# Strip turn reworked: adjacency transposes moved to a later chunk of the projection, and the two halves of t turned by PE transpose and added on the Vector engine

A Trainium2 kernel in raw Bass, reviewed for correctness before it was run.

## The reference

~~~python
import numpy as np
import jax
import jax.numpy as jnp
def _softmax(x, axis=-1):
    return jax.nn.softmax(x, axis=axis)
def _gelu(x):
    return jax.nn.gelu(x, approximate=True)
def _silu(x):
    return jax.nn.silu(x)
def _sigmoid(x):
    return jax.nn.sigmoid(x)
def _layernorm(x, axis=-1, eps=1e-05):
    m = jnp.mean(x, axis=axis, keepdims=True)
    v = jnp.var(x, axis=axis, keepdims=True)
    return (x - m) / jnp.sqrt(v + eps)
def _scatter_add(tgt, idx, src, axis=0):
    return tgt.at[idx].add(src)
def _segment_sum(src, seg, n):
    return jax.ops.segment_sum(src, seg, n)
kernel_name = 'mk_adj_preln_d1_adj_r2_5b83a6'
def setup_inputs(seed: int=0):
    np.random.seed(seed)
    _w = jnp.asarray
    def _rec_inputs():
        import jax
        import jax.numpy as jnp
        _gk = jax.random.key(seed)
        x = 0.0001732 + 1 * jax.random.normal(jax.random.fold_in(_gk, 1), (5120, 64), jnp.float32)
        _a = jax.random.bernoulli(jax.random.fold_in(_gk, 2), 0.000390625, (5120, 5120))
        _af = _a.astype(jnp.float32)
        _af = _af * jax.random.uniform(jax.random.fold_in(_gk, 3), (5120, 5120), jnp.float32, 0.05, 0.02)
        adj = _af
        return (x, adj)
    x, adj = _rec_inputs()
    def _L0_gnn_setup():
        import jax, jax.numpy as jnp
        import numpy as np
        N_USERS = 2048
        N_ITEMS = 3072
        EMB = 64
        LN_EPS = 1e-05
        key = jax.random.key(seed)
        ks = jax.random.split(key, 10)
        N = N_USERS + N_ITEMS
        ego = jax.random.normal(ks[0], (N, EMB), jnp.float32)
        adj = (jax.random.uniform(ks[1], (N, N), jnp.float32) < 0.01).astype(jnp.float32) * 0.02
        xav = float(np.sqrt(6.0 / (EMB + EMB)))
        W_u = jax.random.uniform(ks[2], (EMB, EMB), jnp.float32, -xav, xav)
        W_i = jax.random.uniform(ks[3], (EMB, EMB), jnp.float32, -xav, xav)
        diag_u = jax.random.uniform(ks[4], (N_USERS,), jnp.float32, 0.99, 1.01)
        diag_i = jax.random.uniform(ks[5], (N_ITEMS,), jnp.float32, 0.99, 1.01)
        par_u = jax.random.uniform(ks[6], (2,), jnp.float32, 0.0, 0.99)
        par_i = jax.random.uniform(ks[7], (2,), jnp.float32, 0.0, 0.99)
        ln_gamma = jnp.ones((EMB,), jnp.float32)
        ln_beta = jnp.zeros((EMB,), jnp.float32)
        return {'ego_embeddings': ego, 'adj': adj, 'W_u': W_u, 'diag_u': diag_u, 'par_u': par_u, 'W_i': W_i, 'diag_i': diag_i, 'par_i': par_i, 'ln_gamma': ln_gamma, 'ln_beta': ln_beta}
    _L0_gnn_all = _L0_gnn_setup()
    _L0_gnn_in = {k: v for k, v in _L0_gnn_all.items() if k in ('W_u', 'diag_u', 'par_u', 'W_i', 'diag_i', 'par_i', 'ln_gamma', 'ln_beta')}
    del _L0_gnn_all
    return {'x': x, 'adj': adj, 'L0_gnn_W_u': _L0_gnn_in['W_u'], 'L0_gnn_diag_u': _L0_gnn_in['diag_u'], 'L0_gnn_par_u': _L0_gnn_in['par_u'], 'L0_gnn_W_i': _L0_gnn_in['W_i'], 'L0_gnn_diag_i': _L0_gnn_in['diag_i'], 'L0_gnn_par_i': _L0_gnn_in['par_i'], 'L0_gnn_ln_gamma': _L0_gnn_in['ln_gamma'], 'L0_gnn_ln_beta': _L0_gnn_in['ln_beta']}
def reference(x, adj, L0_gnn_W_u, L0_gnn_diag_u, L0_gnn_par_u, L0_gnn_W_i, L0_gnn_diag_i, L0_gnn_par_i, L0_gnn_ln_gamma, L0_gnn_ln_beta):
    import jax
    import jax.numpy as jnp
    def _L0_gnn_ref(ego_embeddings, adj, W_u, diag_u, par_u, W_i, diag_i, par_i, ln_gamma, ln_beta):
        import jax, jax.numpy as jnp
        import numpy as np
        N_USERS = 2048
        N_ITEMS = 3072
        EMB = 64
        LN_EPS = 1e-05
        nu = diag_u.shape[0]
        res = ego_embeddings
        ego_u = ego_embeddings[:nu]
        ego_i = ego_embeddings[nu:]
        u = par_u[0] * par_u[1] * (diag_u[:, None] * ego_u @ W_u) + ego_u
        i = par_i[0] * par_i[1] * (diag_i[:, None] * ego_i @ W_i) + ego_i
        e = jnp.concatenate([u, i], axis=0)
        h = adj @ (adj.T @ e)
        mu = jnp.mean(h, axis=-1, keepdims=True)
        var = jnp.var(h, axis=-1, keepdims=True)
        out = (h - mu) * jax.lax.rsqrt(var + LN_EPS) * ln_gamma + ln_beta + res
        return out
    h = jnp.maximum(_layernorm(x, axis=-1), 0.0)
    x = x + _L0_gnn_ref(h, adj, L0_gnn_W_u, L0_gnn_diag_u, L0_gnn_par_u, L0_gnn_W_i, L0_gnn_diag_i, L0_gnn_par_i, L0_gnn_ln_gamma, L0_gnn_ln_beta)
    return x
_drawn_inputs = setup_inputs
def setup_inputs(seed=0):
    import zlib
    import numpy as np
    out = dict(_drawn_inputs(seed))
    spreads = {'L0_gnn_ln_gamma': (1.0, 0.2), 'L0_gnn_ln_beta': (0.0, 0.1)}
    factors = {'L0_gnn_diag_u': 8.0, 'L0_gnn_W_i': 4.257, 'L0_gnn_diag_i': 8.0}
    for name, (base, spread) in spreads.items():
        noise = np.random.default_rng([zlib.crc32(name.encode()), seed]).standard_normal(out[name].shape)
        drawn = base * np.exp(spread * noise) if base else spread * noise
        out[name] = jnp.asarray(drawn.astype(out[name].dtype))
    for name, factor in factors.items():
        out[name] = (out[name] * factor).astype(out[name].dtype)
    return out
~~~

## The kernel before

This version passed the check below.

~~~python
import numpy as np
import concourse.bass as bass
from concourse import mybir
from contextlib import ExitStack
FP32 = mybir.dt.float32
ALU = mybir.AluOpType
ACT = mybir.ActivationFunctionType
AX = mybir.AxisListType
P = 128
N = 5120
D = 64
USERS = 2048
EPS = 1e-5
TILES = N // P
USER_TILES = USERS // P
ITEM_TILES = TILES - USER_TILES
CHUNK = 8
CHUNKS = TILES // CHUNK
W = 256
KB = W // P
STRIPS = N // W
PAIRS = STRIPS // 2
HALF = CHUNK // 2 * P
TURN = 16
Q = 32
QUADS = P // Q
PE_CHUNK = 0
BATCH = 2
BATCHES = (CHUNKS - 1) // BATCH
BATCH_COLS = BATCH * CHUNK * P
COPIES = [(u, a) for a in range(QUADS) for u in range(QUADS)]
POOL_COPIES, ACT_COPIES, DVE_COPIES = COPIES[0:2], COPIES[2:9], COPIES[9:16]
GROUP = 512 // P
GROUPS = CHUNK * KB // GROUP
USES = 1 + GROUPS
assert USES % 2 == 1
def gnn_kernel(nc, x, adj, w_u, diag_u, par_u, w_i, diag_i, par_i, gamma, beta, out, resid_dram):
    def rows_of(t, c):
        lo, hi = c * CHUNK, (c + 1) * CHUNK
        if hi <= USER_TILES:
            return t[0:USERS, :].rearrange("(p r) m -> p r m", r=USER_TILES)[:, lo:hi, :]
        lo, hi = lo - USER_TILES, hi - USER_TILES
        return t[USERS:N, :].rearrange("(p r) m -> p r m", r=ITEM_TILES)[:, lo:hi, :]
    adj_rows = [rows_of(adj, c) for c in range(CHUNKS)]
    x_rows = [rows_of(x, c) for c in range(CHUNKS)]
    out_rows = [rows_of(out, c) for c in range(CHUNKS)]
    resid_rows = [rows_of(resid_dram, c) for c in range(CHUNKS)]
    ctx = ExitStack()
    with ctx:
        def sb(name, shape):
            return ctx.enter_context(nc.sbuf_tensor(name, shape, FP32))
        def sem(name):
            return ctx.enter_context(nc.semaphore(name))
        a_in = sb("a_in", [P, 2 * CHUNKS, CHUNK, W])
        at_pe = sb("at_pe", [P, 2, KB, CHUNK * P])
        at_batch = sb("at_batch", [P, 2, BATCHES, KB, BATCH_COLS])
        moved = sb("moved", [P, BATCHES, KB * BATCH_COLS])
        e_sb = sb("e_sb", [P, TILES, D])
        tT_sb = sb("tT_sb", [P, W])
        t_sb = sb("t_sb", [P, KB, D])
        ident = sb("ident", [P, P])
        fold = sb("fold", [P, D])
        center = sb("center", [P, P])
        gamma_sb = sb("gamma_sb", [P, D])
        eps_sb = sb("eps_sb", [P, 1])
        zero_sb = sb("zero_sb", [P, 1])
        first = at_batch[:, 1, :, :, :].rearrange("p g k n -> p (g k n)")
        first_e = e_sb[:, :, :].rearrange("p r d -> p (r d)")
        last_ = a_in[:, 0:CHUNKS, :, :].rearrange("p s r m -> p (s r m)")
        def cut(base, at, *shape):
            n = int(np.prod(shape))
            v = base[:, at:at + n]
            if len(shape) == 2:
                v = v.rearrange("p (a b) -> p a b", b=shape[1])
            return v
        at = 0
        resid = cut(first, at, TILES, D); at += TILES * D
        h_sb = cut(first, at, TILES, D); at += TILES * D
        hT_sb = cut(first, at, 2, 512); at += 2 * 512
        sq0 = cut(first_e, 0, CHUNKS, 512)
        w2_u = cut(first, at, P); at += P
        w2_i = cut(first, at, P); at += P
        diag_sb = cut(first, at, TILES); at += TILES
        par_sb = cut(first, at, 4); at += 4
        par2_sb = cut(first, at, 2); at += 2
        beta_sb = cut(first, at, D); at += D
        sum0 = cut(first, at, TILES); at += TILES
        var0 = cut(first, at, TILES); at += TILES
        std0 = cut(first, at, TILES); at += TILES
        assert at <= BATCHES * KB * BATCH_COLS
        at = 0
        yT = cut(last_, at, CHUNKS, 512); at += CHUNKS * 512
        sq1 = cut(moved[:, 0, :], 0, CHUNKS, 512)
        y_sb = cut(last_, at, TILES, D); at += TILES * D
        var1 = cut(last_, at, CHUNKS, CHUNK); at += TILES
        std1 = cut(last_, at, CHUNKS, CHUNK); at += TILES
        resid1 = cut(last_, at, TILES, D); at += TILES * D
        assert at <= CHUNKS * CHUNK * W
        acc = ctx.enter_context(nc.psum_tensor("acc", [P, CHUNKS, 512], FP32))
        t_ps = ctx.enter_context(nc.psum_tensor("t_ps", [P, 512], FP32))
        turn = ctx.enter_context(nc.psum_tensor("turn", [P, 2, 512], FP32))
        x_landed = [sem(f"x_landed{c}") for c in range(CHUNKS)]
        small_landed = sem("small_landed")
        a_landed = [sem(f"a_landed{s}") for s in range(2 * CHUNKS)]
        consts_made = sem("consts_made")
        w2_zeroed = sem("w2_zeroed")
        pool_order = sem("pool_order")
        dve_order = sem("dve_order")
        act_order = sem("act_order")
        centered0 = sem("centered0")
        squared0 = sem("squared0")
        var0_made = sem("var0_made")
        std0_made = sem("std0_made")
        h_made = sem("h_made")
        h_transposed = sem("h_transposed")
        hT_copied = sem("hT_copied")
        hw_made = sem("hw_made")
        e_made = sem("e_made")
        resid_made = sem("resid_made")
        resid_parked = sem("resid_parked")
        resid_landed = [sem(f"resid_landed{c}") for c in range(CHUNKS)]
        projected = [[sem(f"projected{b}_{c}") for c in range(CHUNKS)] for b in range(2)]
        batch_moved = [[sem(f"batch_moved{b}_{g}") for g in range(BATCHES)] for b in range(2)]
        transposed = [[sem(f"transposed{b}_{g}") for g in range(BATCHES)] for b in range(2)]
        tT_copied = sem("tT_copied")
        turn_filled = sem("turn_filled")
        turn_emptied = sem("turn_emptied")
        applied = [sem(f"applied{b}") for b in range(2)]
        acc_final = sem("acc_final")
        yT_copied = sem("yT_copied")
        y_centered = sem("y_centered")
        squared1 = sem("squared1")
        var1_made = sem("var1_made")
        std1_made = sem("std1_made")
        y_scaled = sem("y_scaled")
        y_made = sem("y_made")
        out_stored = sem("out_stored")
        def quadrant_copy(b, g, u, a):
            slot = b * CHUNKS + 1 + g * BATCH
            src = a_in[u * Q:(u + 1) * Q, slot:slot + BATCH, :, :].rearrange(
                "p c r (k g i) -> p k (c r) g i", k=KB, g=QUADS)
            dst = moved[a * Q:(a + 1) * Q, g, :].rearrange("p (k r g i) -> p k r g i", k=KB, g=QUADS, i=Q)
            return dst[:, :, :, u, :], src[:, :, :, a, :]
        def wait_batch(engine, i, b, g, peeled):
            if not (peeled and b == 0):
                engine.wait_ge(transposed[1 - b][g], (i + b) * TURN)
            for c in range(1 + g * BATCH, 1 + (g + 1) * BATCH):
                engine.wait_ge(a_landed[b * CHUNKS + c], (i + 1) * TURN)
        with nc.Block() as block:
            @block.sync
            def _(sp):
                for c in range(CHUNKS):
                    sp.dma_start(resid[:, c * CHUNK:(c + 1) * CHUNK, :], x_rows[c]).then_inc(x_landed[c], 16)
                def load(b, c, column):
                    slot = b * CHUNKS + c
                    sp.dma_start(a_in[:, slot, :, :], adj_rows[c][:, :, bass.ds(column, W)])\
                        .then_inc(a_landed[slot], 16)
                for b in range(2):
                    for c in range(CHUNKS):
                        load(b, c, b * W)
                for c in range(CHUNKS):
                    sp.wait_ge(resid_made, c + 1)
                    sp.dma_start(resid_rows[c], resid[:, c * CHUNK:(c + 1) * CHUNK, :]).then_inc(resid_parked, 16)
                with sp.Fori(1, PAIRS) as i:
                    for b in range(2):
                        for c in range(CHUNKS):
                            if c != PE_CHUNK:
                                sp.wait_ge(batch_moved[b][(c - 1) // BATCH], i * TURN)
                            sp.wait_ge(projected[b][c], i * TURN)
                            load(b, c, (i * 2 + b) * W)
                sp.wait_ge(acc_final, 1)
                for c in range(CHUNKS):
                    sp.dma_start(resid1[:, c * CHUNK:(c + 1) * CHUNK, :], resid_rows[c]).then_inc(resid_landed[c], 16)
                for c in range(CHUNKS):
                    sp.wait_ge(y_made, c + 1)
                    sp.dma_start(out_rows[c], y_sb[:, c * CHUNK:(c + 1) * CHUNK, :]).then_inc(out_stored, 16)
                sp.wait_ge(out_stored, 16 * CHUNKS)
            @block.gpsimd
            def _(pool):
                g = nc.gpsimd
                g.memset(ident[:, :], 0.0).then_inc(pool_order, 1)
                g.memset(fold[:, :], 0.0).then_inc(pool_order, 1)
                g.memset(center[:, :], 0.0).then_inc(pool_order, 1)
                g.memset(w2_u, 0.0).then_inc(w2_zeroed, 1)
                g.memset(w2_i, 0.0).then_inc(w2_zeroed, 1)
                g.memset(eps_sb[:, :], EPS).then_inc(consts_made, 1)
                g.memset(zero_sb[:, :], 0.0).then_inc(pool_order, 1)
                pool.wait_ge(pool_order, 4)
                g.memset(center[0:D, 0:D], -1.0 / D).then_inc(pool_order, 1)
                g.memset(center[D:P, D:P], -1.0 / D).then_inc(pool_order, 1)
                pool.wait_ge(pool_order, 6)
                g.affine_select(out=ident[:, :], in_=ident[:, :], compare_op=ALU.not_equal, fill=1.0,
                                base=0, pattern=[[-1, P]], channel_multiplier=1).then_inc(consts_made, 1)
                g.affine_select(out=fold[:, :], in_=fold[:, :], compare_op=ALU.not_equal, fill=1.0,
                                base=0, pattern=[[-1, D]], channel_multiplier=1).then_inc(pool_order, 1)
                pool.wait_ge(pool_order, 7)
                g.affine_select(out=fold[:, :], in_=fold[:, :], compare_op=ALU.not_equal, fill=1.0,
                                base=-D, pattern=[[-1, D]], channel_multiplier=1).then_inc(consts_made, 1)
                g.affine_select(out=center[:, :], in_=center[:, :], compare_op=ALU.not_equal, fill=1.0 - 1.0 / D,
                                base=0, pattern=[[-1, P]], channel_multiplier=1).then_inc(consts_made, 1)
                def move_pair(i, peeled):
                    for b in range(2):
                        for g in range(BATCHES):
                            wait_batch(pool, i, b, g, peeled)
                            for n, (u, a) in enumerate(POOL_COPIES):
                                dst, src = quadrant_copy(b, g, u, a)
                                if n == 0:
                                    zero = zero_sb[u * Q:(u + 1) * Q, :].unsqueeze(2).unsqueeze(3).to_broadcast(
                                        [Q, KB, BATCH * CHUNK, Q])
                                    nc.gpsimd.tensor_tensor(dst, src, zero, ALU.subtract)\
                                        .then_inc(batch_moved[b][g], 1)
                                else:
                                    nc.gpsimd.tensor_copy(dst, src).then_inc(batch_moved[b][g], 1)
                for c in range(CHUNKS):
                    r = resid[:, c * CHUNK:(c + 1) * CHUNK, :]
                    pool.wait_ge(h_made, c + 1)
                    nc.gpsimd.tensor_tensor(r, r, h_sb[:, c * CHUNK:(c + 1) * CHUNK, :], ALU.add).then_inc(pool_order, 1)
                pool.wait_ge(small_landed, 16 * 10)
                for c in range(CHUNKS):
                    r = resid[:, c * CHUNK:(c + 1) * CHUNK, :]
                    pool.wait_ge(pool_order, 8 + c)
                    nc.gpsimd.tensor_tensor(r, r, beta_sb.unsqueeze(1).to_broadcast([P, CHUNK, D]), ALU.add)\
                        .then_inc(resid_made, 1)
                pool.wait_ge(consts_made, 4)
                pool.wait_ge(resid_made, CHUNKS)
                move_pair(0, True)
                with pool.Fori(1, PAIRS) as i:
                    move_pair(i, False)
                for g in range(BATCHES):
                    pool.wait_ge(batch_moved[1][g], PAIRS * TURN)
                for c in range(CHUNKS):
                    y = y_sb[:, c * CHUNK:(c + 1) * CHUNK, :]
                    pool.wait_ge(resid_landed[c], 16)
                    pool.wait_ge(y_scaled, c + 1)
                    nc.gpsimd.tensor_tensor(y, y, resid1[:, c * CHUNK:(c + 1) * CHUNK, :], ALU.add).then_inc(y_made, 1)
            @block.scalar
            def _(act):
                s = nc.scalar
                act.dma_start(diag_sb[:, 0:USER_TILES], diag_u.rearrange("(p r) -> p r", p=P)).then_inc(small_landed, 16)
                act.dma_start(diag_sb[:, USER_TILES:TILES], diag_i.rearrange("(p r) -> p r", p=P)).then_inc(small_landed, 16)
                act.dma_start(par_sb[:, 0:2], par_u.unsqueeze(0).to_broadcast([P, 2])).then_inc(small_landed, 16)
                act.dma_start(par_sb[:, 2:4], par_i.unsqueeze(0).to_broadcast([P, 2])).then_inc(small_landed, 16)
                act.dma_start(gamma_sb[:, :], gamma.unsqueeze(0).to_broadcast([P, D])).then_inc(small_landed, 16)
                act.dma_start(beta_sb, beta.unsqueeze(0).to_broadcast([P, D])).then_inc(small_landed, 16)
                act.wait_ge(w2_zeroed, 2)
                act.dma_start(w2_u[0:D, 0:D], w_u).then_inc(small_landed, 16)
                act.dma_start(w2_u[D:P, D:P], w_u).then_inc(small_landed, 16)
                act.dma_start(w2_i[0:D, 0:D], w_i).then_inc(small_landed, 16)
                act.dma_start(w2_i[D:P, D:P], w_i).then_inc(small_landed, 16)
                act.wait_ge(consts_made, 4)
                for c in range(CHUNKS):
                    act.wait_ge(centered0, c + 1)
                    s.activation(sq0[:, c, :], h_sb[:, c * CHUNK:(c + 1) * CHUNK, :].rearrange("p r d -> p (r d)"),
                                 ACT.Square).then_inc(squared0, 1)
                for c in range(CHUNKS):
                    act.wait_ge(var0_made, c + 1)
                    s.activation(std0[:, c * CHUNK:(c + 1) * CHUNK], var0[:, c * CHUNK:(c + 1) * CHUNK],
                                 ACT.Sqrt, scale=1.0 / D, bias=eps_sb[:, 0:1]).then_inc(std0_made, 1)
                for c in range(CHUNKS):
                    act.wait_ge(h_transposed, c + 1)
                    if c >= 2:
                        act.wait_ge(hw_made, c - 1)
                    s.copy(hT_sb[:, c % 2, :], turn[:, 0, :]).then_inc(hT_copied, 1)
                def take_t(st):
                    act.wait_ge(turn_filled, st * USES)
                    s.copy(t_sb[:, :, :].rearrange("p k d -> p (k d)"), turn[:, 0, 0:KB * D]).then_inc(turn_emptied, 1)
                def pair(i, peeled):
                    for b in range(2):
                        st = i * 2 + b
                        if not (peeled and b == 0):
                            take_t(st)
                        for n in range(GROUPS):
                            act.wait_ge(turn_filled, st * USES + 1 + n)
                            s.copy(at_pe[:, b, :, :].rearrange("p k n -> p (k n)")[:, n * 512:(n + 1) * 512],
                                   turn[:, (1 + n) % 2, :]).then_inc(turn_emptied, 1)
                        for g in range(BATCHES):
                            wait_batch(act, i, b, g, peeled)
                            for u, a in ACT_COPIES:
                                dst, src = quadrant_copy(b, g, u, a)
                                s.copy(dst, src).then_inc(batch_moved[b][g], 1)
                pair(0, True)
                with act.Fori(1, PAIRS) as i:
                    pair(i, False)
                take_t(STRIPS)
                def copy_yT(c):
                    act.wait_ge(acc_final, c + 1)
                    s.copy(yT[:, c, :], acc[:, c, :]).then_inc(yT_copied, 1)
                copy_yT(0)
                copy_yT(1)
                for c in range(CHUNKS):
                    act.wait_ge(y_centered, c + 1)
                    s.activation(sq1[:, c, :], acc[:, c, :], ACT.Square).then_inc(squared1, 1)
                    if c + 2 < CHUNKS:
                        copy_yT(c + 2)
                    act.wait_ge(var1_made, c + 1)
                    s.activation(std1[:, c, :], var1[:, c, :], ACT.Sqrt, scale=1.0 / D,
                                 bias=eps_sb[:, 0:1]).then_inc(std1_made, 1)
            @block.vector
            def _(dve):
                v = nc.vector
                done = [0]
                def ordered(ins):
                    done[0] += 1
                    ins.then_inc(dve_order, 1)
                    dve.wait_ge(dve_order, done[0])
                def tiles(t, c):
                    return t[:, c * CHUNK:(c + 1) * CHUNK, :]
                def per_tile(t, c):
                    return t[:, c * CHUNK:(c + 1) * CHUNK].unsqueeze(2).to_broadcast([P, CHUNK, D])
                for c in range(CHUNKS):
                    dve.wait_ge(x_landed[c], 16)
                    sums = sum0[:, c * CHUNK:(c + 1) * CHUNK]
                    ordered(v.reduce_sum(sums, tiles(resid, c), AX.X))
                    ordered(v.tensor_scalar(sums, sums, 1.0 / D, None, ALU.mult))
                    v.tensor_tensor(tiles(h_sb, c), tiles(resid, c), per_tile(sum0, c), ALU.subtract)\
                        .then_inc(centered0, 1)
                for c in range(CHUNKS):
                    dve.wait_ge(squared0, c + 1)
                    v.reduce_sum(var0[:, c * CHUNK:(c + 1) * CHUNK],
                                 sq0[:, c, :].rearrange("p (r d) -> p r d", d=D), AX.X).then_inc(var0_made, 1)
                dve.wait_ge(small_landed, 16 * 10)
                for j, (lo, hi) in enumerate(((0, USER_TILES), (USER_TILES, TILES))):
                    ordered(v.tensor_tensor(par2_sb[:, j:j + 1], par_sb[:, 2 * j:2 * j + 1],
                                            par_sb[:, 2 * j + 1:2 * j + 2], ALU.mult))
                    ordered(v.tensor_scalar(diag_sb[:, lo:hi], diag_sb[:, lo:hi], par2_sb[:, j:j + 1], None, ALU.mult))
                for c in range(CHUNKS):
                    dve.wait_ge(std0_made, c + 1)
                    r = std0[:, c * CHUNK:(c + 1) * CHUNK]
                    ordered(v.reciprocal(r, r))
                    v.scalar_tensor_tensor(out=tiles(h_sb, c), in0=tiles(h_sb, c), scalar=0.0,
                                           in1=per_tile(std0, c), op0=ALU.max, op1=ALU.mult).then_inc(h_made, 1)
                for c in range(CHUNKS):
                    dve.wait_ge(hw_made, c + 1)
                    ordered(v.tensor_tensor(tiles(e_sb, c), acc[:, c, :].rearrange("p (r d) -> p r d", d=D),
                                            per_tile(diag_sb, c), ALU.mult))
                    v.tensor_tensor(tiles(e_sb, c), tiles(e_sb, c), tiles(h_sb, c), ALU.add).then_inc(e_made, 1)
                def copy_batch(i, b, g, peeled=False):
                    wait_batch(dve, i, b, g, peeled)
                    for u, a in DVE_COPIES:
                        dst, src = quadrant_copy(b, g, u, a)
                        v.tensor_copy(dst, src).then_inc(batch_moved[b][g], 1)
                def transpose_batch(i, b, g):
                    dve.wait_ge(batch_moved[b][g], (i + 1) * TURN)
                    v.transpose(at_batch[:, b, g, :, :].rearrange("p k n -> p (k n)"), moved[:, g, :])\
                        .then_inc(transposed[b][g], TURN)
                def pair(i, peeled):
                    for b in range(2):
                        copy_batch(i, b, 0, peeled)
                        if peeled and b == 1:
                            dve.wait_ge(resid_parked, 16 * CHUNKS)
                        if not (peeled and b == 0):
                            transpose_batch(i + b - 1, 1 - b, 1)
                        copy_batch(i, b, 1, peeled)
                        dve.wait_ge(projected[b][CHUNKS - 1], (i + 1) * TURN)
                        v.tensor_copy(tT_sb[:, :], t_ps[:, 0:W]).then_inc(tT_copied, 1)
                        if not peeled:
                            dve.wait_ge(applied[b], i * TURN)
                        transpose_batch(i, b, 0)
                pair(0, True)
                with dve.Fori(1, PAIRS) as i:
                    pair(i, False)
                transpose_batch(PAIRS - 1, 1, 1)
                def by_half(t, c):
                    return tiles(t, c).rearrange("p (h r) d -> p r h d", h=2)
                for c in range(CHUNKS):
                    dve.wait_ge(squared1, c + 1)
                    v.reduce_sum(var1[:, c, :], sq1[:, c, :].rearrange("p (r d) -> p r d", d=D), AX.X)\
                        .then_inc(var1_made, 1)
                    dve.wait_ge(std1_made, c + 1)
                    ordered(v.reciprocal(std1[:, c, :], std1[:, c, :]))
                    rstd = std1[:, c, :].unsqueeze(2).to_broadcast([P, CHUNK, D])
                    ys = sq1[:, c, :].rearrange("p (r d) -> p r d", d=D)
                    ordered(v.tensor_tensor(ys, acc[:, c, :].rearrange("p (r d) -> p r d", d=D), rstd, ALU.mult))
                    v.tensor_tensor(by_half(y_sb, c), ys.rearrange("p (r h) d -> p r h d", h=2),
                                    gamma_sb[:, :].unsqueeze(1).unsqueeze(1).to_broadcast([P, CHUNK // 2, 2, D]),
                                    ALU.mult).then_inc(y_scaled, 1)
            @block.tensor
            def _(pe):
                t = nc.tensor
                pe.wait_ge(consts_made, 4)
                pe.wait_ge(small_landed, 16 * 10)
                for c in range(CHUNKS):
                    pe.wait_ge(h_made, c + 1)
                    if c:
                        pe.wait_ge(hT_copied, c)
                    for j in range(CHUNK // 2):
                        pairs = h_sb[:, c * CHUNK + 2 * j:c * CHUNK + 2 * j + 2, :].rearrange("p r d -> p (r d)")
                        ins = t.transpose(turn[:, 0, j * P:(j + 1) * P], pairs, ident[:, :])
                    ins.then_inc(h_transposed, 1)
                    pe.wait_ge(hT_copied, c + 1)
                    w2 = w2_u if c * CHUNK < USER_TILES else w2_i
                    for j in range(CHUNK // 2):
                        ins = t.matmul(acc[:, c, j * P:(j + 1) * P], hT_sb[:, c % 2, j * P:(j + 1) * P], w2,
                                       start=True, stop=True)
                    ins.then_inc(hw_made, 1)
                def fill_turn(st, slot, n, first_strip):
                    use = 1 + n
                    if use >= 2 and not (first_strip and use == 2):
                        pe.wait_ge(turn_emptied, st * USES + use - 2)
                    for j in range(GROUP):
                        r, k = (n * GROUP + j) % CHUNK, (n * GROUP + j) // CHUNK
                        ins = t.transpose(turn[:, use % 2, j * P:(j + 1) * P],
                                          a_in[:, slot, r, k * P:(k + 1) * P], ident[:, :])
                    ins.then_inc(turn_filled, 1)
                def project(st, i, b, first_strip=False):
                    for c in range(CHUNKS):
                        slot = b * CHUNKS + c
                        pe.wait_ge(a_landed[slot], (i + 1) * TURN)
                        if first_strip:
                            pe.wait_ge(e_made, c + 1)
                        for r in range(CHUNK):
                            if c == PE_CHUNK and r % 2 == 0:
                                fill_turn(st, slot, r // 2, first_strip)
                            o = (r % 2) * D
                            ins = t.matmul(t_ps[o:o + D, 0:W], e_sb[:, c * CHUNK + r, :], a_in[:, slot, r, :],
                                           start=(c == 0 and r < 2), stop=(c == CHUNKS - 1 and r >= CHUNK - 2))
                        ins.then_inc(projected[b][c], TURN)
                def turn_t(st):
                    pe.wait_ge(tT_copied, st + 1)
                    pe.wait_ge(turn_emptied, (st + 1) * USES - 1)
                    for k in range(KB):
                        ins = t.matmul(turn[:, 0, k * D:(k + 1) * D], tT_sb[:, k * P:(k + 1) * P], fold[:, :],
                                       start=True, stop=True)
                    ins.then_inc(turn_filled, 1)
                def apply(st, i, b, begin=False, end=False):
                    pe.wait_ge(turn_emptied, (st + 1) * USES)
                    for c in range(CHUNKS):
                        g, n = divmod(c - 1, BATCH)
                        if c != PE_CHUNK and n == 0:
                            pe.wait_ge(transposed[b][g], (i + 1) * TURN)
                        for k in range(KB):
                            for hf in range(2):
                                if c == PE_CHUNK:
                                    rows = at_pe[:, b, k, hf * HALF:(hf + 1) * HALF]
                                else:
                                    o = n * CHUNK * P + hf * HALF
                                    rows = at_batch[:, b, g, k, o:o + HALF]
                                ins = t.matmul(acc[hf * D:(hf + 1) * D, c, :], t_sb[:, k, :], rows,
                                               start=(begin and k == 0), stop=(end and k == KB - 1))
                        if end:
                            ins.then_inc(acc_final, 1)
                    if not end:
                        ins.then_inc(applied[b], TURN)
                project(0, 0, 0, first_strip=True)
                turn_t(0)
                project(1, 0, 1)
                apply(0, 0, 0, begin=True)
                with pe.Fori(1, PAIRS) as i:
                    turn_t(i * 2 - 1)
                    project(i * 2, i, 0)
                    apply(i * 2 - 1, i - 1, 1)
                    turn_t(i * 2)
                    project(i * 2 + 1, i, 1)
                    apply(i * 2, i, 0)
                turn_t(STRIPS - 1)
                apply(STRIPS - 1, PAIRS - 1, 1, end=True)
                for c in range(CHUNKS):
                    pe.wait_ge(yT_copied, c + 1)
                    for r in range(CHUNK // 2):
                        ins = t.matmul(acc[:, c, r * P:(r + 1) * P], yT[:, c, r * P:(r + 1) * P], center[:, :],
                                       start=True, stop=True)
                    ins.then_inc(y_centered, 1)
_INS = ['x', 'adj', 'L0_gnn_W_u', 'L0_gnn_diag_u', 'L0_gnn_par_u', 'L0_gnn_W_i', 'L0_gnn_diag_i', 'L0_gnn_par_i',
        'L0_gnn_ln_gamma', 'L0_gnn_ln_beta']
def kernel(**inputs):
    import numpy as _np
    import concourse.bacc as _bacc
    from concourse import mybir as _mybir
    from concourse.bass_utils import run_bass_kernel_spmd as _run
    nc = _bacc.Bacc("TRN2", target_bir_lowering=False, num_devices=1)
    arrays, args = {}, []
    for name in _INS:
        a = _np.ascontiguousarray(inputs[name])
        arrays[f"in_{name}_dram"] = a
        args.append(nc.dram_tensor(f"in_{name}_dram", a.shape, _mybir.dt.from_np(a.dtype), kind="ExternalInput").ap())
    out = nc.dram_tensor("out_0_dram", (N, D), _mybir.dt.float32, kind="ExternalOutput").ap()
    resid = nc.dram_tensor("resid_dram", (N, D), _mybir.dt.float32, kind="Internal").ap()
    gnn_kernel(nc, *args, out, resid)
    r = _run(nc, [arrays], core_ids=[0])
    return r.results[0]["out_0_dram"]
~~~

## The change

The change takes the fold matmul and the ScalarE evacuation of t off the critical path. PE now turns `tT_sb` with two plain transposes into `turn` bank 0, and VectorE adds the two 64-column halves straight from PSUM into `t_sb`. The transposes of chunk 0 are issued during chunk `TURN_AT` = 2 of the projection, so the previous strip's t has time to leave bank 0. The `fold` constant disappears and the turn counters are rebuilt around four uses per strip plus two new semaphores, `t_turned` and `t_made`.

~~~diff
--- before.py
+++ after.py
@@ -24,17 +24,17 @@
 TURN = 16
 Q = 32
 QUADS = P // Q
 PE_CHUNK = 0
+TURN_AT = 2
 BATCH = 2
 BATCHES = (CHUNKS - 1) // BATCH
 BATCH_COLS = BATCH * CHUNK * P
 COPIES = [(u, a) for a in range(QUADS) for u in range(QUADS)]
 POOL_COPIES, ACT_COPIES, DVE_COPIES = COPIES[0:2], COPIES[2:9], COPIES[9:16]
 GROUP = 512 // P
 GROUPS = CHUNK * KB // GROUP
-USES = 1 + GROUPS
-assert USES % 2 == 1
+assert GROUPS % 2 == 0
 def gnn_kernel(nc, x, adj, w_u, diag_u, par_u, w_i, diag_i, par_i, gamma, beta, out, resid_dram):
     def rows_of(t, c):
         lo, hi = c * CHUNK, (c + 1) * CHUNK
         if hi <= USER_TILES:
@@ -58,9 +58,8 @@
         e_sb = sb("e_sb", [P, TILES, D])
         tT_sb = sb("tT_sb", [P, W])
         t_sb = sb("t_sb", [P, KB, D])
         ident = sb("ident", [P, P])
-        fold = sb("fold", [P, D])
         center = sb("center", [P, P])
         gamma_sb = sb("gamma_sb", [P, D])
         eps_sb = sb("eps_sb", [P, 1])
         zero_sb = sb("zero_sb", [P, 1])
@@ -105,9 +104,8 @@
         consts_made = sem("consts_made")
         w2_zeroed = sem("w2_zeroed")
         pool_order = sem("pool_order")
         dve_order = sem("dve_order")
-        act_order = sem("act_order")
         centered0 = sem("centered0")
         squared0 = sem("squared0")
         var0_made = sem("var0_made")
         std0_made = sem("std0_made")
@@ -124,8 +122,10 @@
         transposed = [[sem(f"transposed{b}_{g}") for g in range(BATCHES)] for b in range(2)]
         tT_copied = sem("tT_copied")
         turn_filled = sem("turn_filled")
         turn_emptied = sem("turn_emptied")
+        t_turned = sem("t_turned")
+        t_made = sem("t_made")
         applied = [sem(f"applied{b}") for b in range(2)]
         acc_final = sem("acc_final")
         yT_copied = sem("yT_copied")
         y_centered = sem("y_centered")
@@ -165,9 +165,9 @@
                     for b in range(2):
                         for c in range(CHUNKS):
                             if c != PE_CHUNK:
                                 sp.wait_ge(batch_moved[b][(c - 1) // BATCH], i * TURN)
-                            sp.wait_ge(projected[b][c], i * TURN)
+                            sp.wait_ge(projected[b][max(c, TURN_AT)], i * TURN)
                             load(b, c, (i * 2 + b) * W)
                 sp.wait_ge(acc_final, 1)
                 for c in range(CHUNKS):
                     sp.dma_start(resid1[:, c * CHUNK:(c + 1) * CHUNK, :], resid_rows[c]).then_inc(resid_landed[c], 16)
@@ -178,25 +178,19 @@
             @block.gpsimd
             def _(pool):
                 g = nc.gpsimd
                 g.memset(ident[:, :], 0.0).then_inc(pool_order, 1)
-                g.memset(fold[:, :], 0.0).then_inc(pool_order, 1)
                 g.memset(center[:, :], 0.0).then_inc(pool_order, 1)
                 g.memset(w2_u, 0.0).then_inc(w2_zeroed, 1)
                 g.memset(w2_i, 0.0).then_inc(w2_zeroed, 1)
                 g.memset(eps_sb[:, :], EPS).then_inc(consts_made, 1)
                 g.memset(zero_sb[:, :], 0.0).then_inc(pool_order, 1)
-                pool.wait_ge(pool_order, 4)
+                pool.wait_ge(pool_order, 3)
                 g.memset(center[0:D, 0:D], -1.0 / D).then_inc(pool_order, 1)
                 g.memset(center[D:P, D:P], -1.0 / D).then_inc(pool_order, 1)
-                pool.wait_ge(pool_order, 6)
+                pool.wait_ge(pool_order, 5)
                 g.affine_select(out=ident[:, :], in_=ident[:, :], compare_op=ALU.not_equal, fill=1.0,
                                 base=0, pattern=[[-1, P]], channel_multiplier=1).then_inc(consts_made, 1)
-                g.affine_select(out=fold[:, :], in_=fold[:, :], compare_op=ALU.not_equal, fill=1.0,
-                                base=0, pattern=[[-1, D]], channel_multiplier=1).then_inc(pool_order, 1)
-                pool.wait_ge(pool_order, 7)
-                g.affine_select(out=fold[:, :], in_=fold[:, :], compare_op=ALU.not_equal, fill=1.0,
-                                base=-D, pattern=[[-1, D]], channel_multiplier=1).then_inc(consts_made, 1)
                 g.affine_select(out=center[:, :], in_=center[:, :], compare_op=ALU.not_equal, fill=1.0 - 1.0 / D,
                                 base=0, pattern=[[-1, P]], channel_multiplier=1).then_inc(consts_made, 1)
                 def move_pair(i, peeled):
                     for b in range(2):
@@ -217,12 +211,12 @@
                     nc.gpsimd.tensor_tensor(r, r, h_sb[:, c * CHUNK:(c + 1) * CHUNK, :], ALU.add).then_inc(pool_order, 1)
                 pool.wait_ge(small_landed, 16 * 10)
                 for c in range(CHUNKS):
                     r = resid[:, c * CHUNK:(c + 1) * CHUNK, :]
-                    pool.wait_ge(pool_order, 8 + c)
+                    pool.wait_ge(pool_order, 6 + c)
                     nc.gpsimd.tensor_tensor(r, r, beta_sb.unsqueeze(1).to_broadcast([P, CHUNK, D]), ALU.add)\
                         .then_inc(resid_made, 1)
-                pool.wait_ge(consts_made, 4)
+                pool.wait_ge(consts_made, 3)
                 pool.wait_ge(resid_made, CHUNKS)
                 move_pair(0, True)
                 with pool.Fori(1, PAIRS) as i:
                     move_pair(i, False)
@@ -246,9 +240,9 @@
                 act.dma_start(w2_u[0:D, 0:D], w_u).then_inc(small_landed, 16)
                 act.dma_start(w2_u[D:P, D:P], w_u).then_inc(small_landed, 16)
                 act.dma_start(w2_i[0:D, 0:D], w_i).then_inc(small_landed, 16)
                 act.dma_start(w2_i[D:P, D:P], w_i).then_inc(small_landed, 16)
-                act.wait_ge(consts_made, 4)
+                act.wait_ge(consts_made, 3)
                 for c in range(CHUNKS):
                     act.wait_ge(centered0, c + 1)
                     s.activation(sq0[:, c, :], h_sb[:, c * CHUNK:(c + 1) * CHUNK, :].rearrange("p r d -> p (r d)"),
                                  ACT.Square).then_inc(squared0, 1)
@@ -260,29 +254,23 @@
                     act.wait_ge(h_transposed, c + 1)
                     if c >= 2:
                         act.wait_ge(hw_made, c - 1)
                     s.copy(hT_sb[:, c % 2, :], turn[:, 0, :]).then_inc(hT_copied, 1)
-                def take_t(st):
-                    act.wait_ge(turn_filled, st * USES)
-                    s.copy(t_sb[:, :, :].rearrange("p k d -> p (k d)"), turn[:, 0, 0:KB * D]).then_inc(turn_emptied, 1)
                 def pair(i, peeled):
                     for b in range(2):
                         st = i * 2 + b
-                        if not (peeled and b == 0):
-                            take_t(st)
                         for n in range(GROUPS):
-                            act.wait_ge(turn_filled, st * USES + 1 + n)
+                            act.wait_ge(turn_filled, st * GROUPS + n + 1)
                             s.copy(at_pe[:, b, :, :].rearrange("p k n -> p (k n)")[:, n * 512:(n + 1) * 512],
-                                   turn[:, (1 + n) % 2, :]).then_inc(turn_emptied, 1)
+                                   turn[:, n % 2, :]).then_inc(turn_emptied, 1)
                         for g in range(BATCHES):
                             wait_batch(act, i, b, g, peeled)
                             for u, a in ACT_COPIES:
                                 dst, src = quadrant_copy(b, g, u, a)
                                 s.copy(dst, src).then_inc(batch_moved[b][g], 1)
                 pair(0, True)
                 with act.Fori(1, PAIRS) as i:
                     pair(i, False)
-                take_t(STRIPS)
                 def copy_yT(c):
                     act.wait_ge(acc_final, c + 1)
                     s.copy(yT[:, c, :], acc[:, c, :]).then_inc(yT_copied, 1)
                 copy_yT(0)
@@ -342,11 +330,17 @@
                 def transpose_batch(i, b, g):
                     dve.wait_ge(batch_moved[b][g], (i + 1) * TURN)
                     v.transpose(at_batch[:, b, g, :, :].rearrange("p k n -> p (k n)"), moved[:, g, :])\
                         .then_inc(transposed[b][g], TURN)
+                def add_halves(st):
+                    dve.wait_ge(t_turned, st + 1)
+                    halves = turn[:, 0, 0:KB * P].rearrange("p (k h d) -> p k d h", k=KB, h=2)
+                    v.reduce_sum(t_sb[:, :, :], halves, AX.X).then_inc(t_made, 1)
                 def pair(i, peeled):
                     for b in range(2):
                         copy_batch(i, b, 0, peeled)
+                        if not (peeled and b == 0):
+                            add_halves(i * 2 + b - 1)
                         if peeled and b == 1:
                             dve.wait_ge(resid_parked, 16 * CHUNKS)
                         if not (peeled and b == 0):
                             transpose_batch(i + b - 1, 1 - b, 1)
@@ -358,8 +352,9 @@
                         transpose_batch(i, b, 0)
                 pair(0, True)
                 with dve.Fori(1, PAIRS) as i:
                     pair(i, False)
+                add_halves(STRIPS - 1)
                 transpose_batch(PAIRS - 1, 1, 1)
                 def by_half(t, c):
                     return tiles(t, c).rearrange("p (h r) d -> p r h d", h=2)
                 for c in range(CHUNKS):
@@ -376,9 +371,9 @@
                                     ALU.mult).then_inc(y_scaled, 1)
             @block.tensor
             def _(pe):
                 t = nc.tensor
-                pe.wait_ge(consts_made, 4)
+                pe.wait_ge(consts_made, 3)
                 pe.wait_ge(small_landed, 16 * 10)
                 for c in range(CHUNKS):
                     pe.wait_ge(h_made, c + 1)
                     if c:
@@ -393,14 +388,15 @@
                         ins = t.matmul(acc[:, c, j * P:(j + 1) * P], hT_sb[:, c % 2, j * P:(j + 1) * P], w2,
                                        start=True, stop=True)
                     ins.then_inc(hw_made, 1)
                 def fill_turn(st, slot, n, first_strip):
-                    use = 1 + n
-                    if use >= 2 and not (first_strip and use == 2):
-                        pe.wait_ge(turn_emptied, st * USES + use - 2)
+                    if not (first_strip and n < 2):
+                        pe.wait_ge(turn_emptied, st * GROUPS + n - 1)
+                        if n == 0:
+                            pe.wait_ge(t_made, st)
                     for j in range(GROUP):
                         r, k = (n * GROUP + j) % CHUNK, (n * GROUP + j) // CHUNK
-                        ins = t.transpose(turn[:, use % 2, j * P:(j + 1) * P],
+                        ins = t.transpose(turn[:, n % 2, j * P:(j + 1) * P],
                                           a_in[:, slot, r, k * P:(k + 1) * P], ident[:, :])
                     ins.then_inc(turn_filled, 1)
                 def project(st, i, b, first_strip=False):
                     for c in range(CHUNKS):
@@ -408,23 +404,24 @@
                         pe.wait_ge(a_landed[slot], (i + 1) * TURN)
                         if first_strip:
                             pe.wait_ge(e_made, c + 1)
                         for r in range(CHUNK):
-                            if c == PE_CHUNK and r % 2 == 0:
-                                fill_turn(st, slot, r // 2, first_strip)
+                            if c == TURN_AT and r % 2 == 0:
+                                fill_turn(st, b * CHUNKS + PE_CHUNK, r // 2, first_strip)
                             o = (r % 2) * D
                             ins = t.matmul(t_ps[o:o + D, 0:W], e_sb[:, c * CHUNK + r, :], a_in[:, slot, r, :],
                                            start=(c == 0 and r < 2), stop=(c == CHUNKS - 1 and r >= CHUNK - 2))
                         ins.then_inc(projected[b][c], TURN)
                 def turn_t(st):
                     pe.wait_ge(tT_copied, st + 1)
-                    pe.wait_ge(turn_emptied, (st + 1) * USES - 1)
+                    pe.wait_ge(turn_emptied, (st + 1) * GROUPS)
                     for k in range(KB):
-                        ins = t.matmul(turn[:, 0, k * D:(k + 1) * D], tT_sb[:, k * P:(k + 1) * P], fold[:, :],
-                                       start=True, stop=True)
-                    ins.then_inc(turn_filled, 1)
+                        ins = t.transpose(turn[:, 0, k * P:(k + 1) * P], tT_sb[:, k * P:(k + 1) * P],
+                                          ident[:, :])
+                    ins.then_inc(t_turned, 1)
                 def apply(st, i, b, begin=False, end=False):
-                    pe.wait_ge(turn_emptied, (st + 1) * USES)
+                    pe.wait_ge(turn_emptied, (st + 1) * GROUPS)
+                    pe.wait_ge(t_made, st + 1)
                     for c in range(CHUNKS):
                         g, n = divmod(c - 1, BATCH)
                         if c != PE_CHUNK and n == 0:
                             pe.wait_ge(transposed[b][g], (i + 1) * TURN)
~~~

## The check

The check is the build for the chip, then a run in the instruction-level simulator with its race detector on. The run must end, and the outputs must be finite and agree with the reference within bounds. The ways it can end:

A. it passes
B. a data race: two accesses to the same memory (SBUF, PSUM or DRAM) that nothing orders, a PSUM bank conflict among them
C. a semaphore race: a wait that different increments can meet, or an increment or clear that is not ordered with a wait and can change what the wait sees
D. deadlock or hang: instructions wait on each other for ever, whether the build finds the cycle, the simulator stops, or the run times out
E. NaN or inf turns up in an output or on the way
F. wrong values: finite, but they differ from the reference by more than the check allows
G. a read of memory that was never written or still holds another tile's data, or an access out of bounds
H. the build refuses the kernel: no space, an operand or instruction that the hardware rules do not allow, or a check of the builder such as low-precision accumulation
I. the chip stops the program with an error

## The review, before the run

Constants: GROUPS = 4, STRIPS = 20, PAIRS = 10. PE runs turn_t(s), project(s+1), apply(s), turn_t(s+1) throughout.

**`turn` bank 0, the riskiest place.** It now has three users: fills n = 0 and 2 (PE writes, ACT reads), and `turn_t` (PE writes, DVE reads).
- turn_t(s) waits `turn_emptied >= (st + 1) * GROUPS`, so all four ACT copies of strip s are over.
- Fill n = 0 of strip s waits `turn_emptied >= 4s - 1`, which is copy n = 2 of strip s-1. It also waits `t_made >= s`, which is add_halves(s-1).
- Fill n = 1 waits 4s, fill n = 2 waits 4s+1 and fill n = 3 waits 4s+2. Each is the previous copy out of the same bank.
- In strip 0, fills 0 and 1 skip the wait. PE has already waited `hT_copied` 5, so bank 0 is free.
- While DVE reads bank 0, PE cannot reach the next fill of that bank, and ACT has nothing to read there. No bank conflict remains.

**`t_sb`.** The writer is now DVE and the reader is apply(s), which waits `t_made, st + 1`. For reuse, add_halves(s) waits `t_turned` s+1. PE raises that after apply(s-1) in program order, including s = 1, where apply(0) precedes the loop.

**`tT_sb` and `t_ps`.** project(s+1) follows turn_t(s), which waited `tT_copied`. DVE rewrites `tT_sb` only after `projected[b][4]` of the next strip, which follows turn_t.

**`a_in` slot 0.** It is now read until chunk 2. SP waits `projected[b][max(c, TURN_AT)]`, and that increment sits on the last matmul of chunk 2, after all four fills. The fills name `b * CHUNKS + PE_CHUNK` explicitly, and that slot's `a_landed` was waited at c = 0.

**`at_pe`.** ACT overwrites side b for strip s+2 only after a fill of project(s+2), which PE issues after apply(s).

**Deadlock.** In strip s, DVE runs copy_batch(s, 0), then add_halves(s-1), then transpose_batch(s-1, 1).
- copy_batch(s, 0) needs its own earlier transpose and the loads of chunks 1 and 2. Those loads hang on strip s-2's moves.
- add_halves(s-1) needs turn_t(s-1), which needs apply(s-2). That needs transposed(s-2, 1), done by DVE one strip earlier.
- ACT's turn copies of strip s-1 follow its moves of strip s-2, which need transposed(s-3, 1), also earlier.
- PE's `t_made` wait in project(s) comes after turn_t(s-1), and nothing DVE does before add_halves(s-1) needs project(s). No cycle closes.
- At the end, add_halves(19) waits 20, and turn_t(19) supplies it. `transpose_batch(PAIRS - 1, 1, 1)` follows, and apply(19) waits for both.

**Pool constants.** `pool_order` counts 3 memsets, then 5 after the center blocks, then 6 to 10 in the residual adds. The waits are 3, 5 and 6 + c. `consts_made` reaches 3 (eps, ident, center), and all three waiters use 3. No use of `fold`, `USES` or `take_t` is left.

**Layout.** Transposed `tT_sb` gives columns h*64 + d for each k. The view `p (k h d) -> p k d h` is [128, 2, 64, 2], and the reduction over X gives [128, 2, 64], the shape of `t_sb`. This is the same sum as the fold matmul. The pattern has three free dims and one PSUM input, all fp32, so a build refusal is unlikely. All 256 columns are written before the read.

**Epilogue aliasing.** yT and `resid1` reuse the b = 0 slots after `acc_final`. apply(19) first waits `t_made` 20, which follows every move of strip 18 through DVE's waits on `batch_moved`. Removing `take_t` loses no order that is needed.

**Semaphore races.** Each of `t_turned`, `t_made`, `turn_filled` and `turn_emptied` has one incrementing engine.

Least trusted: the handover of bank 0 between `turn_t`, `add_halves` and fill n = 0. It closes by the `t_made, st` wait.

A 93%, B 2%, C 1%, D 1%, E 0.5%, F 1%, G 0.5%, H 1%, I 0%

Forecast: A

## The result

The version passed the check.

## An earlier try

An earlier version of this change failed with a data race:

~~~text
PsumBankConflict: PSUM bank conflict (core 0): DVE READ(t_ps) and the earlier PE WRITE(t_ps) both use PSUM bank 5, partitions 0-31, and nothing orders them: the earlier instruction is PE instruction #109 and engine DVE is only synchronized with PE instructions through #98. Two engines may not access one 2048-byte PSUM bank within the same 32-partition quadrant at the same time, reads included and whether or not their bytes overlap (here partitions 0-63 on PE and 0-127 on DVE): the bank is one single-ported RAM per partition and the hardware does not arbitrate. On trn2 the NEFF runs to completion and NRT reports TRAINIUM_NC_ERROR_TYPE_PSUM_COLLISION (NRT_EXEC_COMPLETED_WITH_ERR, code 1004), a colliding read can return corrupted data and a colliding Activation or DVE write is mostly dropped; measured for every pairing of a PE write, an Activation read or write and a DVE read or write in one block, clean across quadrants and across banks. Order the two with a semaphore wait, or put them on different banks. (neuron-cc's scheduler fences such pairs, in a pass concourse does not run; Tile serializes the accesses to each PSUM bank.)
[cut]
~~~

From that version to this one:

~~~diff
--- before.py
+++ after.py
@@ -25,6 +25,7 @@
 Q = 32
 QUADS = P // Q
 PE_CHUNK = 0
+TURN_AT = 2
 BATCH = 2
 BATCHES = (CHUNKS - 1) // BATCH
 BATCH_COLS = BATCH * CHUNK * P
@@ -165,7 +166,7 @@
                         for c in range(CHUNKS):
                             if c != PE_CHUNK:
                                 sp.wait_ge(batch_moved[b][(c - 1) // BATCH], i * TURN)
-                            sp.wait_ge(projected[b][c], i * TURN)
+                            sp.wait_ge(projected[b][max(c, TURN_AT)], i * TURN)
                             load(b, c, (i * 2 + b) * W)
                 sp.wait_ge(acc_final, 1)
                 for c in range(CHUNKS):
@@ -332,7 +333,7 @@
                         .then_inc(transposed[b][g], TURN)
                 def add_halves(st):
                     dve.wait_ge(t_turned, st + 1)
-                    halves = t_ps[:, W:W + KB * P].rearrange("p (k h d) -> p k d h", k=KB, h=2)
+                    halves = turn[:, 0, 0:KB * P].rearrange("p (k h d) -> p k d h", k=KB, h=2)
                     v.reduce_sum(t_sb[:, :, :], halves, AX.X).then_inc(t_made, 1)
                 def pair(i, peeled):
                     for b in range(2):
@@ -390,6 +391,8 @@
                 def fill_turn(st, slot, n, first_strip):
                     if not (first_strip and n < 2):
                         pe.wait_ge(turn_emptied, st * GROUPS + n - 1)
+                        if n == 0:
+                            pe.wait_ge(t_made, st)
                     for j in range(GROUP):
                         r, k = (n * GROUP + j) % CHUNK, (n * GROUP + j) // CHUNK
                         ins = t.transpose(turn[:, n % 2, j * P:(j + 1) * P],
@@ -402,16 +405,17 @@
                         if first_strip:
                             pe.wait_ge(e_made, c + 1)
                         for r in range(CHUNK):
-                            if c == PE_CHUNK and r % 2 == 0:
-                                fill_turn(st, slot, r // 2, first_strip)
+                            if c == TURN_AT and r % 2 == 0:
+                                fill_turn(st, b * CHUNKS + PE_CHUNK, r // 2, first_strip)
                             o = (r % 2) * D
                             ins = t.matmul(t_ps[o:o + D, 0:W], e_sb[:, c * CHUNK + r, :], a_in[:, slot, r, :],
                                            start=(c == 0 and r < 2), stop=(c == CHUNKS - 1 and r >= CHUNK - 2))
                         ins.then_inc(projected[b][c], TURN)
                 def turn_t(st):
                     pe.wait_ge(tT_copied, st + 1)
+                    pe.wait_ge(turn_emptied, (st + 1) * GROUPS)
                     for k in range(KB):
-                        ins = t.transpose(t_ps[:, W + k * P:W + (k + 1) * P], tT_sb[:, k * P:(k + 1) * P],
+                        ins = t.transpose(turn[:, 0, k * P:(k + 1) * P], tT_sb[:, k * P:(k + 1) * P],
                                           ident[:, :])
                     ins.then_inc(t_turned, 1)
                 def apply(st, i, b, begin=False, end=False):
~~~

## Why

The risk lay in where the turned t waits while VectorE adds its halves. The earlier try settles one half of that question.

**The earlier try.** `turn_t` wrote `t_ps[:, W + k * P:...]`, and `add_halves` read those columns after `dve.wait_ge(t_turned, st + 1)`. PE went straight on into the next `project`, whose matmuls write `t_ps[o:o + D, 0:W]`. The columns differ, but `t_ps` is one 2 KiB bank. Nothing made those matmuls wait for the VectorE read. The tool names a DVE read and a PE write in bank 5 with "nothing orders them", with partitions 0-63 on the PE side. That fits a projection matmul at `o = 0` against `add_halves`. The other VectorE read of `t_ps`, the `tT_sb` copy, waits for the last projection chunk, and `turn_t` then waits for `tT_copied`.

**The new place.** The turned t now sits in `turn[:, 0, ...]`. The next strip's projection goes into `t_ps`, another bank, so PE can run chunks 0 and 1 beside the read. PE comes back to that `turn` bank at fill n = 0, in chunk `TURN_AT`.
- PE after VectorE: fill n = 0 of strip s has `pe.wait_ge(t_made, st)`. The value s is reached when `add_halves(s-1)` completes.
- PE after ScalarE: `turn_t(s)` has `pe.wait_ge(turn_emptied, (st + 1) * GROUPS)`, so all four copies of strip s are over.
- VectorE after PE: `t_turned` is incremented by the last transpose itself.

**Small slips that would break it (not run).**
- Without the `t_made` line, the only wait at fill n = 0 is `turn_emptied >= 4s - 1`. `turn_t(s-1)` has already waited for 4s, so that wait holds nothing back. The fill would be unordered with the VectorE read of the same bank, the conflict of the earlier try in another place, and could overwrite the turned t before it is read.
- Without the wait in `turn_t`, the last value PE had seen is 4s + 2, from fill n = 3. That covers copies 0 and 1. Copy n = 2 reads bank 0 of `turn` and would be unordered with the transposes.
- Moving the fills to chunk 2 alone is no protection. It gives VectorE time, but time orders nothing.

**`a_in` slot 0.** The fills now read it during chunk 2. `sp.wait_ge(projected[b][max(c, TURN_AT)], i * TURN)` makes the reload wait for the last matmul of chunk 2, which follows all four fills. With the old index 0, the reload could overwrite rows that are still to be transposed (not run).

**`t_sb`.** `apply(s)` waits `t_made, st + 1`. VectorE rewrites `t_sb` only after `turn_t(s+1)`, which follows `apply(s)` in PE order.

**No cycle.** PE waits for `t_made` s inside `project(s)`. VectorE reaches `add_halves(s-1)` after `copy_batch` of strip s, batch 0. That needs earlier transposes and loads that depend on strip s-2 or older. It does not need `project(s)`.

**Values.** `p (k h d) -> p k d h` reduced over h adds column d to column 64 + d, the same sum as the removed fold matmul.

The pass does not test each wait by itself. The earlier try differs in the bank, the chunk and three waits at once, so no run says which of them are strictly needed.

## On a chip

No run on a chip is shown. The PSUM page of the Trainium skill says that two engines in one bank and quadrant at the same time raise an error rather than stall, and that an increment should sit on the producing instruction; the code meets both, so no open hazard is visible there. Whether the later fills and the VectorE addition save time is also open, since no timing is shown.

## The review in hindsight

The forecast was right. The deciding step was taking `turn` bank 0 as one resource with three kinds of use and finding a wait for each handover: "It also waits `t_made >= s`, which is add_halves(s-1)." That wait separates PE's next write from the VectorE read. The review also gave the wait that frees the bank from ScalarE before `turn_t`.

It followed the second consequence of moving the fills, the longer life of `a_in` slot 0, down to the `max(c, TURN_AT)` index.

It treated the end of the kernel separately too. `acc_final` first rises after chunk 0 of the last `apply`, before that call waits for any `transposed`. The review closed the reuse of the b = 0 slots through `t_made` 20, which is one wait that covers that early increment; `tT_copied` 20, awaited in `turn_t(19)`, already follows the same moves in VectorE order.

No real flaw shows in the argument.

## What to carry to other kernels

When a PSUM result moves from one engine's hands to another's, list every use of the whole bank, disjoint columns included, and find the wait for each handover; the earlier try failed with different columns of one bank. A wait on an older counter may already be satisfied, so check which engine's read it actually covers. When reads of a buffer move later in a loop, move the wait that lets the buffer be reloaded as well.
